# A change to a kernel

A Trainium2 kernel in raw Bass. Each change is traced through the code before it is run; then its result is given, and at the end why.

## The inputs

The reference program's inputs, by name, type and shape:

~~~text
L0_attn_x: float32 [16, 256, 128]
L0_attn_wq: float32 [128, 128]
L0_attn_bq: float32 [128]
L0_attn_wk: float32 [128, 128]
L0_attn_bk: float32 [128]
L0_attn_wv: float32 [128, 128]
L0_attn_bv: float32 [128]
L0_attn_wo: float32 [128, 128]
L0_attn_bo: float32 [128]
L0_attn_wi1: float32 [64, 128]
L0_attn_bi1: float32 [64]
L0_attn_wi2: float32 [1, 64]
L0_attn_bi2: float32 [1]
L0_ffn_wg: float32 [128, 8]
L0_ffn_w1: float32 [8, 128, 256]
L0_ffn_w3: float32 [8, 128, 256]
L0_ffn_w2: float32 [8, 256, 128]
L1_attn_w_qkv: float32 [128, 3072]
L1_attn_w_out: float32 [1024, 128]
L1_ffn_gate_w: float32 [8, 128]
L1_ffn_w_up: float32 [8, 256, 128]
L1_ffn_w_down: float32 [8, 128, 256]
L1_ffn_expert_bias: float32 [8]
L2_attn_Wq: float32 [128, 128]
L2_attn_Wk: float32 [128, 128]
L2_attn_Wv: float32 [128, 128]
L2_attn_Wqkv: float32 [384, 128]
L2_attn_bqkv: float32 [384]
L2_attn_Wop: float32 [32, 128]
L2_attn_W2: float32 [1, 32]
L2_attn_b2: float32 [1]
L2_ffn_w1_w: float32 [512, 128]
L2_ffn_w1_s: float32 [512]
L2_ffn_w2_w: float32 [512, 128]
L2_ffn_w2_s: float32 [512]
L2_ffn_h1_w: float32 [512, 512]
L2_ffn_h1_s: float32 [512]
L2_ffn_h2_w: float32 [512, 512]
L2_ffn_h2_s: float32 [512]
L2_ffn_w3_w: float32 [128, 512]
L2_ffn_w3_s: float32 [128]
L3_attn_Wq: float32 [128, 1024]
L3_attn_Wk: float32 [128, 1024]
L3_attn_Wv: float32 [128, 1024]
L3_attn_Wo: float32 [1024, 128]
L3_attn_bo: float32 [128]
L3_ffn_kernel: float32 [128, 128]
L3_ffn_bias: float32 [128]
L3_ffn_a: float32 [128, 16]
L3_ffn_b: float32 [16, 128]
~~~

## The kernel

This version passes the check below. Parts that the changes do not touch are left out, as marked.

~~~python
import numpy as np
import concourse.bass as bass
from concourse import mybir
from contextlib import ExitStack
B, S, D = 16, 256, 128
TILES = B * S // 128
PASSES = B // 2
H0, HD0 = 16, 8
KEEP = int(S * 0.3)
E0, CAP, HID0 = 8, 512, 256
ROW = D + E0
HEADS, HD = 16, 64
# ... lines 13 to 20 left out
PACKS = {
    "const": [("ident", 128), ("blockones", 128), ("lowerblk", 128), ("dist", 256), ("iota", 128),
              ("tileno", 256), ("pidx", 1), ("tri", 512), ("headmask", 4), ("vsel", 512), ("bits", 45), ("tri8", 64), ("win", G2)],
    "l0": [("wqT", 128), ("wkT", 128), ("wvT", 128), ("woT", 128), ("wi1T", 64), ("wi2rep", 128),
           ("bq", 1), ("bk", 1), ("bv", 1), ("bi1", 1), ("bi2", 1), ("bo", 128), ("wg", 32)],
    "f0": [("w1", E0 * HID0), ("w3", E0 * HID0), ("w2", E0 * HID0)],
    "l1": [("wv", 1024), ("wout", 1024), ("up", E1 * HID1), ("down", E1 * HID1), ("gw", E1), ("eb", E1)],
    "l2": [("wq", 128), ("wqkv", 384), ("wop", 128), ("w2c", 1), ("b2", 1), ("bq", 1), ("bk", 1), ("bv", 1),
           ("w1", HID2), ("w2", HID2), ("h1", C2 * HID2), ("h2", C2 * HID2), ("w3", HID2),
           ("s1", C2), ("s2", C2), ("hs1", C2), ("hs2", C2), ("s3", 128)],
    "l3": [("wv", 1024), ("wout", 1024), ("kernel", 128), ("bias", 128), ("bo", 128), ("aT", 128), ("b", 128)],
    "qk1": [("wq", 1024), ("wk", 1024)],
    "qk3": [("wq", 1024), ("wk", 1024)],
    "masks": [("m1", 384), ("m3", 384)],
}
LOADS = (("const",), ("l0",), ("f0",), ("l1",), ("l2", "l3"), ("qk1", "qk3", "masks"))
def width(pack):
    return sum(n for _, n in PACKS[pack])
class Sig:
    def __init__(self, nc, ctx, name, n, ahead=0, early=0, after=None):
        self.s = after.s if after else ctx.enter_context(nc.semaphore(name))
        self.n, self.ahead, self.early, self.base = n, ahead, early, after.end() if after else n
    def at(self, i, k):
# ... lines 44 to 48 left out
def program(nc, ins, out):
# ... lines 50 to 52 left out
    with ctx:
# ... lines 54 to 73 left out
        def sem(name):
            return ctx.enter_context(nc.semaphore(name))
# ... lines 76 to 81 left out
        x_t = sb("x_sb", (TILES + 4) * D)
        x_sb = x_t[:, :].rearrange("p (t d) -> p t d", d=D)
        regions = {p: sb("w_" + p, width(p)) for p in ("const", "l0", "f0", "l1", "l2")}
        regions["l3"] = regions["f0"]
        W = {p: views(regions[p], p) for p in ("const", "l0", "f0", "l1", "l2", "l3")}
        qk_t = sb("qk", 4 * HEADS * HD)
        qk_raw = {"qk1": qk_t[:, 0:2 * HEADS * HD], "qk3": qk_t[:, 2 * HEADS * HD:]}
# ... lines 89 to 96 left out
        C = W["const"]
# ... lines 98 to 113 left out
        w_in, w_all = {}, {}
        for packs in LOADS:
            for p in packs:
                w_in[p], w_all[p] = (sem("in_" + "_".join(packs)) if p == packs[0] else w_in[packs[0]]), 16 * len(packs)
        phase_end = sem("phase_end")
        weights_split, qk_rest, weights_rest = sem("weights_split"), sem("qk_rest"), sem("weights_rest")
        stored = sem("stored")
        rows_d = nc.dram_tensor("normed_rows", (B * S, ROW), F32, kind="Internal").ap()
        res_d = nc.dram_tensor("residual", (B * S, D), F32, kind="Internal").ap()
        acc_d = nc.dram_tensor("even_experts", (B * S, D), F32, kind="Internal").ap()
        rows_v, res_v, acc_v = (d.rearrange("(t p) c -> p t c", p=128) for d in (rows_d, res_d, acc_d))
        rows_out = sem("rows_out")
# ... lines 126 to 143 left out
        def need(eng, s, n):
            if n > 0:
                eng.wait_ge(s, n)
        u32 = lambda ap: ap.bitcast(U32)
# ... lines 148 to 154 stand in the diff
        scratch_b = top[0]
        rows_at = top[0]
        rows_all = carve(TILES * D)
        carve(E0 * CT * ROW - TILES * D)
        xg_cols = work[:, rows_at:rows_at + E0 * CT * ROW]
        xg = xg_cols.rearrange("p (t c) -> p t c", c=ROW)
        SPLIT1_AT = 19000 - 2 * HEADS * HD
        xnT_at = top[0]
        xnT_all = carve(TILES * D)
        scT = carve(2, 128)
        idx = carve(E0 * CT).bitcast(U32)
# ... lines 166 to 170 left out
        eq8 = carve(256 * CT).bitcast(BF16).rearrange("p (j a c) -> p j a c", a=2, c=CT)
        lo16 = carve(128).bitcast(BF16).rearrange("p (i b e) -> p i b e", b=B, e=E0)
        lists16 = carve(256 * CT * 2).bitcast(BF16).rearrange("p (j a k w) -> p j a k w", a=2, k=CT, w=2)
        lists_rhs = lists16.rearrange("p (i b e) a k w -> p i b e a (k w)", b=B, e=E0)
# ... lines 175 to 177 left out
        oh = [fresh[:, n * E0 * 32:(n + 1) * E0 * 32].bitcast(BF16).rearrange("p (e s) -> p e s", s=64) for n in range(OH_BUFS)]
        in_l2 = arena(regions["l2"], width("l2"))
# ... lines 180 to 183 left out
        in_l1 = arena(regions["l1"], width("l1"))
# ... lines 185 to 189 left out
        lg_all, ex_all, sc_nat = in_l1(TILES, E0), in_l1(TILES, E0), in_l1(2, B, E0)
# ... lines 191 to 197 left out
        slots = in_l1(E0 * CT * 2)
# ... lines 199 to 202 left out
        LISTS = PS[7][:, 384:384 + E0 * CT * 2]
        SCORES = PS_all[:, 0:2048].rearrange("p (g c) -> p g c", c=512)[:, :, 0:GROUP * KEEP].rearrange("p g (h k) -> p g h k", k=KEEP)
        x_part = [sem(f"x_in{c}") for c in range(4)]
        ident_in = sem("ident_in")
        g_set, d_set, g_stat, g_agg, g_var, g_pow = sem("g_set"), sem("d_set"), sem("g_stat"), sem("g_agg"), sem("g_var"), sem("g_pow")
        g_xn, g_tr, g_xT, g_lg, g_lgT, g_lgn, g_h, g_hd, g_im, g_row = (sem("g_" + n) for n in (
            "normed", "turned", "turned_out", "logits", "logits_out", "logits_turned", "hidden", "hidden_out", "importance", "importance_out"))
        g_sm, g_ex, g_sct, g_bv = sem("g_softmax"), sem("g_exps"), sem("g_scores_turned"), sem("g_bias")
        g_own, g_ownc, g_xnp, g_id = sem("g_own_turned"), sem("g_own_out"), sem("g_normed_pool"), sem("g_ident16")
        a_order = sem("a_order")
        a_sel, a_A, a_qe, a_xse, a_B, a_kse, a_kb, a_va, a_vbe = (sem("a_" + n) for n in (
            "kept", "queries_kept", "queries_out", "kept_out", "values_keys", "keys_out", "key_blocks", "values_out", "value_blocks"))
        a_s, a_sub, a_exp, a_pt, a_pte, a_o, a_nrm, a_out, a_x, a_bias = (sem("a_" + n) for n in (
            "scores", "shifted", "exps", "turned", "turned_out", "heads", "normed", "output", "added", "biased"))
        a_find, a_dec = sem("a_find"), sem("a_decided")
        b_list, b_oh, b_ohu, b_idx, b_pos = sem("b_list"), sem("b_onehot"), sem("b_onehot_used"), sem("b_idx"), sem("b_pos")
        b_got = [sem(f"b_got{e}") for e in range(3)]
        b_zero, b_words = sem("b_zero"), sem("b_list_words")
        def sp_load(sp):
            for s in sigs:
                sp.sem_inc(s.s, s.n)
            xv = ins["x"].rearrange("b (i p) d -> p (b i) d", p=128)
            sp.dma_start(x_sb[:, 0:8, :], xv[:, 0:8, :]).then_inc(x_part[0], 16)
            sp.dma_start(regions["const"][:, 0:128], ins["const"][:, 0:128]).then_inc(ident_in, 16)
            sp.dma_start(x_sb[:, 8:16, :], xv[:, 8:16, :]).then_inc(x_part[1], 16)
            sp.dma_start(regions["l0"][:, :], ins["l0"]).then_inc(w_in["l0"], 16)
            for c in (2, 3):
                sp.dma_start(x_sb[:, 8 * c:8 * c + 8, :], xv[:, 8 * c:8 * c + 8, :]).then_inc(x_part[c], 16)
            sp.dma_start(regions["const"][:, 128:], ins["const"][:, 128:]).then_inc(w_in["const"], 16)
            sp.dma_start(regions["f0"][:, :], ins["f0"]).then_inc(w_in["f0"], 16)
        def sp_rows(sp):
            sp.wait_ge(g_xn, TILES // 4)
            sp.wait_ge(g_xnp, 4)
            sp.dma_start(rows_v[:, :, 0:D], xn_all[:, :, :]).then_inc(rows_out, 16)
            sp.wait_ge(g_sm, 8)
            for n in range(2):
                sp.dma_start(rows_v.rearrange("p (b i) c -> p i b c", i=2)[:, n, :, D:ROW], sc_nat[:, n, :, :]).then_inc(rows_out, 16)
            sp.wait_ge(rows_out, 48)
            sp.wait_ge(g_set, 3)
            for k in range(TILES // 4):
                sp.dma_start(acc_v[:, 4 * k:4 * k + 4, :], x_sb[:, TILES:, :]).then_inc(b_zero, 16)
            sp.wait_ge(b_zero, 16 * TILES // 4)
        def pool_layer0(pool):
            pool.memset(half[:, :], -0.5).then_inc(g_set, 1)
            pool.memset(one[:, :], 1.0).then_inc(g_set, 1)
            pool.memset(x_sb[:, TILES:, :], 0.0).then_inc(g_set, 1)
            pool.wait_ge(g_set, 3)
            for c in range(4):
# ... lines 251 to 253 left out
                for t in range(8 * c + 5, 8 * c + 8):
                    last = pool.tensor_scalar(xn_all[:, t, :], x_sb[:, t, :], mv_all[:, t, 0:1], rstd_all[:, t:t + 1], ALU.subtract, ALU.mult)
                last.then_inc(g_xnp, 1)
            def key_blocks(c):
                pool.wait_ge(a_kse, c + 1)
                need(pool, a_s, 2 * (c - 1))
                pool.tensor_tensor(kblk[c % 2], spread(kselT[c % 2].unsqueeze(1), 4, KEEP),
                                   spread(C["headmask"].unsqueeze(2), 4, KEEP), ALU.mult).then_inc(a_kb, 1)
            def value_blocks(c):
                pool.wait_ge(a_va, c + 1)
                need(pool, a_o, c - 2)
                pool.tensor_tensor(vblk[c % 3][0:KEEP], vals[c % 2][0:KEEP].unsqueeze(1).to_broadcast([KEEP, 4, 128]),
                                   C["vsel"][0:KEEP, :].rearrange("p (j d) -> p j d", d=128), ALU.mult).then_inc(a_vbe, 1)
            def list_words():
                pool.wait_ge(b_list, 4)
                for a in range(2):
# ... lines 270 to 275 stand in the diff
            pool.wait_ge(w_in["const"], 16)
            key_blocks(0)
            value_blocks(0)
            pool.wait_ge(g_bv, 3)
            pool.wait_ge(g_xn, TILES // 4)
            for t in range(B):
                if t + 1 < B:
                    key_blocks(t + 1)
                    value_blocks(t + 1)
# ... lines 285 to 297 stand in the diff
            def rows_turned_out(h):
                act.wait_ge(g_tr, h + 1)
                act.activation(xnT_all[:, 512 * h:512 * h + 512], PS[h % 2][:, :], ACT.Copy).then_inc(g_xT, 1)
# ... lines 301 to 314 left out
            act.wait_ge(w_in["l0"], 16)
# ... lines 316 to 333 left out
            def queries_kept_out(c):
# ... lines 335 to 337 left out
                need(act, a_s, 2 * (c - 1))
# ... lines 339 to 349 left out
            def turned_out(c, groups):
                for j in groups:
                    act.wait_ge(a_pt, 8 * c + j + 1)
                    if j == 0:
                        need(act, a_o, c)
# ... lines 355 to 359 left out
            for t in range(B):
                if t + 1 < B:
# ... lines 362 to 366 left out
                if t + 1 < B:
# ... lines 368 to 371 left out
        def dve_layer0(dve):
            L = W["l0"]
            k = [0]
            def link(ins):
                k[0] += 1
                ins.then_inc(a_order, 1)
                dve.wait_ge(a_order, k[0])
            def normed(c):
                dve.wait_ge(g_pow, c + 1)
                for t in range(8 * c, 8 * c + 5):
                    last = dve.tensor_scalar(xn_all[:, t, :], x_sb[:, t, :], mv_all[:, t, 0:1], rstd_all[:, t:t + 1], ALU.subtract, ALU.mult)
# ... lines 383 to 397 left out
            def shifted(c, q):
                dve.wait_ge(a_s, 2 * c + q + 1)
# ... lines 400 to 415 left out
            def decide(r):
# ... lines 417 to 423 left out
                dve.sem_inc(a_dec, 1)
# ... lines 425 to 432 left out
            def list_chosen():
# ... lines 434 to 437 left out
                dve.sem_inc(a_dec, 1)
# ... lines 439 to 443 left out
            def list_places():
# ... lines 445 to 447 left out
                dve.sem_inc(a_dec, 1)
# ... lines 449 to 451 left out
            def list_rows():
# ... lines 453 to 458 left out
                link(dve.scalar_tensor_tensor(lo16.rearrange("p i b e -> p (i b e)"), hi, -64.0, pos, ALU.mult, ALU.add))
                for a in range(2):
                    link(dve.tensor_tensor(eq8[:, :, a, :], spread(hi.unsqueeze(2), 256, CT),
                                           spread(C["iota"][:, 0:2 * CT].rearrange("p (c a) -> p a c", a=2)[:, a, :].unsqueeze(1), 256, CT), ALU.is_equal))
                dve.sem_inc(b_list, 1)
            def list_sum(m):
                if m % 2:
                    dve.wait_ge(a_A, OH_FROM + (m + 1) // 2 + 2)
                    dve.wait_ge(a_qe, OH_FROM + (m + 1) // 2 + 2)
                else:
                    dve.wait_ge(a_B, OH_FROM + m // 2 + 2)
                    dve.wait_ge(a_va, OH_FROM + m // 2 + 2)
                if m == 0:
                    link(dve.tensor_copy(slots, LISTS))
                else:
                    link(dve.tensor_tensor(slots, slots, LISTS, ALU.add))
                dve.sem_inc(a_dec, 1)
            def list_index():
                sums = slots.rearrange("p (j w) -> p j w", w=2)
                dve.scalar_tensor_tensor(idx, sums[:, :, 0], 128.0, sums[:, :, 1], ALU.mult, ALU.add).then_inc(b_idx, 1)
            def heads_normed(c):
                dve.wait_ge(a_o, c + 1)
# ... lines 481 to 483 left out
            def added(c):
# ... lines 485 to 487 left out
                dve.tensor_tensor(x_sb[:, tt, :], x_sb[:, tt, :], PS[6][:, 256:512].rearrange("p (t d) -> p t d", d=D), ALU.add).then_inc(a_x, 1)
# ... lines 489 to 491 left out
            for c in range(4):
                dve.wait_ge(x_part[c], 16)
                for t in range(8 * c, 8 * c + 8):
                    dve.bn_stats(st_all[:, t, :], x_sb[:, t, :]).then_inc(g_stat, 1)
# ... lines 496 to 501 left out
                dve.tensor_scalar(ve_all[:, 8 * c:8 * c + 8], mv_all[:, 8 * c:8 * c + 8, 1], EPS, None, ALU.add).then_inc(g_var, 1)
            dve.wait_ge(w_in["l0"], 16)
            dve.tensor_copy(bvrep, spread(L["bv"], 128)).then_inc(g_bv, 1)
            normed(3)
            dve.wait_ge(w_in["const"], 16)
# ... lines 507 to 514 left out
            for n in range(2):
                logits = PS[n].rearrange("p (c g e) -> p c g e", g=4, e=32)[:, :, :, 0:E0]
# ... lines 517 to 520 left out
                dve.tensor_tensor(halves(lg_all, n).rearrange("p (g c) e -> p c g e", c=4), logits, spread(mx.unsqueeze(3), 4, 4, E0),
# ... lines 522 to 525 left out
            dve.tensor_reduce(sm_all, ex_all, AX, ALU.add).then_inc(g_sm, 1)
# ... lines 527 to 529 left out
            for n in range(2):
                dve.tensor_tensor(sc_nat[:, n, :, :], ex_all.rearrange("p (b i) e -> p i b e", i=2)[:, n, :, :],
                                  spread(rc_all.rearrange("p (b i) -> p i b", i=2)[:, n, :].unsqueeze(2), B, E0),
                                  ALU.mult).then_inc(g_sm, 1)
            dve.wait_ge(g_ownc, 2)
            for t in range(B):
                shifted(t, 0)
                if t == 0:
                    dve.wait_ge(g_bv, 2)
                    dve.tensor_tensor(bo_eff, PS[6][:, 256:384], L["bo"], ALU.add).then_inc(g_bv, 1)
# ... lines 540 to 543 left out
                if 0 <= 2 * t - 1 < ROUNDS:
                    decide(2 * t - 1)
                if 2 * t < ROUNDS:
                    count(2 * t)
                if t == LIST_STEP:
# ... lines 549 to 559 stand in the diff
                    added(t - 2)
                if t + 2 < B:
                    keep(t + 2, 0)
                    keep(t + 2, 1)
                if 2 * t < ROUNDS:
                    decide(2 * t)
                if 2 * t + 1 < ROUNDS:
# ... lines 567 to 577 stand in the diff
            L = W["l0"]
            def turn(h):
                pe.wait_ge(g_xn, h + 1)
                need(pe, g_xnp, (h + 1) // 2)
                need(pe, g_xT, h - 1)
                for n in range(4):
                    last = pe.transpose(PS[h % 2][:, n * 128:(n + 1) * 128], xn_all[:, 4 * h + n, :], ident)
                last.then_inc(g_tr, 1)
# ... lines 586 to 619 left out
            def onehot_rows(m):
                if m == 0:
                    pe.wait_ge(b_words, 1)
                pe.matmul(LISTS, zero16, zero16[:, 0:E0 * CT * 2], start=True, stop=False, skip_group_check=True)
                for n in range(OH_EACH * m, OH_EACH * (m + 1)):
                    i, b = n % 2, n // 2
                    pe.wait_ge(b_oh, n + 1)
                    for e in range(E0):
                        for a in range(2):
                            last = pe.matmul(LISTS[64 * a:64 * a + 64, e * CT * 2:(e + 1) * CT * 2], oh[n % OH_BUFS][:, e, :], lists_rhs[:, i, b, e, a, :],
                                             start=False, stop=False, skip_group_check=True)
                    last.then_inc(b_ohu, 1)
                pe.matmul(LISTS, zero16, zero16[:, 0:E0 * CT * 2], start=False, stop=True, skip_group_check=True)
            def queries_kept(c):
                step = c - 1
# ... lines 635 to 637 left out
                if 0 <= 2 * step - 1:
                    need(pe, a_dec, 2 * step - 1 if 2 * step - 1 <= ROUNDS else (ROUNDS + 1 if step == LIST_STEP + 1 else ROUNDS + 2))
                if 0 <= 2 * step - 1 < ROUNDS:
                    counts(2 * step - 1)
# ... lines 642 to 648 stand in the diff
                for n in range(2):
                    last = pe.matmul(PS[7][:, 256:256 + KEEP], xn_all[:, 2 * c + n, :], sel[c % 2][:, n, :], start=(n == 0), stop=(n == 1),
                                     skip_group_check=True)
                last.then_inc(a_A, 1)
            def values_keys(c):
                step = c - 1
                pe.wait_ge(a_xse, c + 1)
                pe.wait_ge(a_qe, c + 1)
                if step > 0:
                    need(pe, a_dec, 2 * step if 2 * step <= ROUNDS else (ROUNDS if step == LIST_STEP else ROUNDS + 2))
                if step >= 0 and 2 * step < ROUNDS:
                    counts(2 * step)
                if step == LIST_STEP:
# ... lines 662 to 670 stand in the diff
            def scores(c, q):
                if q == 0:
                    pe.wait_ge(a_kb, c + 1)
                    pe.wait_ge(a_qe, c + 1)
# ... lines 675 to 681 left out
                last.then_inc(a_s, 1)
            def weights_turned(c, groups):
                pe.wait_ge(a_exp, 2 * c + 2)
                for j in groups:
                    need(pe, a_pte, 8 * c + j - 1)
                    if c == LIST_STEP + 1 and j == 0:
                        pe.wait_ge(b_pos, 2)
                    for h in range(2):
                        for q in range(2):
                            last = pe.transpose(PS[4 + j % 2][0:KEEP, h * 256 + q * 128:h * 256 + (q + 1) * 128], P0[c % 2][q][:, 2 * j + h, :], ident)
                    last.then_inc(a_pt, 1)
            def heads(c):
# ... lines 694 to 702 left out
                last.then_inc(a_o, 1)
            def output(c):
                pe.wait_ge(a_nrm, c + 1)
                for n in range(2):
                    last = pe.matmul(PS[6][:, 256 + n * 128:256 + (n + 1) * 128], oT0[c % 2][:, n * 128:(n + 1) * 128], L["woT"], start=True, stop=True,
                                     skip_group_check=True)
                last.then_inc(a_out, 1)
            pe.wait_ge(ident_in, 16)
            pe.wait_ge(w_in["l0"], 16)
            turn(0)
            turn(1)
            hidden(0)
            turn(2)
            importance(0)
            turn(3)
            hidden(1)
            logits(0)
            turn(4)
            own(0, PS[7])
            importance(1)
            turn(5)
            hidden(2)
            turn(6)
            importance(2)
            turn(7)
# ... lines 728 to 732 left out
            pe.wait_ge(w_in["const"], 16)
# ... lines 734 to 737 left out
            for t in range(B):
# ... lines 739 to 742 left out
                if t + 1 < B:
# ... lines 744 to 752 left out
                if t:
                    weights_turned(t - 1, range(0, 4))
                scores(t, 1)
                if t >= 2:
                    output(t - 2)
                if t:
                    weights_turned(t - 1, range(4, 8))
                if t + 1 < B:
# ... lines 761 to 769 left out
            experts_pe(pe, weights_turned, heads, output)
        slot = lambda e, t: bass.IndirectOffsetOnAxis(ap=idx[:, CT * e + t:CT * e + t + 1], axis=0)
        in_xn, in_xnT = arena(work[:, 0:scratch_b], scratch_b), arena(work[:, xnT_at:xnT_at + TILES * D], TILES * D)
        xs = [in_xn(CT, D) for _ in range(2)]
        xeT = [in_xn(512) for _ in range(2)]
        sa = [in_xn(512) for _ in range(2)]
        y = [in_xn(CT, D) for _ in range(2)]
        hh = [in_xnT(2, 512) for _ in range(2)]
# ... lines 778 to 783 stand in the diff
        WIDE = HEADS * HD
        raw1 = views(qk_raw["qk1"], "qk1")
        qk_hi1, wv_hi1 = rounded("l1_qk_hi", "work", SPLIT1_AT, 2, WIDE), rounded("l1_wv_hi", "values1", 0, WIDE)
# ... lines 787 to 789 left out
        L1 = W["l1"]
        def experts_dve(dve, heads_normed, added):
            def scaled(e):
                dve.wait_ge(b_got[e % 3], 16 * CT * (e // 3 + 1))
                if e >= 2:
                    dve.wait_ge(b_tr, e - 1)
                for t in range(CT):
                    r = xg[:, CT * e + t, :]
                    last = dve.tensor_scalar(xs[e % 2][:, t, :], r[:, 0:D], r[:, D + e:D + e + 1], None, ALU.mult)
                last.then_inc(b_xs, 1)
# ... lines 800 to 807 left out
            def out_(e):
                dve.wait_ge(b_dn, e + 1)
                if e >= 2:
# ... lines 811 to 820 stand in the diff
            for e in range(1, E0):
                if e + 1 < E0:
                    scaled(e + 1)
# ... lines 824 to 831 left out
                    dve.wait_ge(weights_split, 3)
                    dve.tensor_tensor(wv_lo1, L1["wv"], wv_hi1.bitcast(F32), ALU.subtract).then_inc(weights_rest, 1)
            out_(E0 - 1)
# ... lines 835 to 845 stand in the diff
                if e == 1:
                    pool.wait_ge(b_acc, 16)
                pool.wait_ge(b_y, e + 1)
                if e >= 2:
# ... lines 850 to 865 stand in the diff
            sp.wait_ge(b_added[1], 16 * CT * E0 // 2)
            sp.wait_ge(b_acc, 16)
            for c in range(4):
                sp.dma_start(x_sb[:, 8 * c:8 * c + 8, :], res_v[:, 8 * c:8 * c + 8, :]).then_inc(x_back[c], 16)
        def experts_act(act, turned_out):
# ... lines 871 to 876 left out
            turned_out(B - 1, range(8))
            evac(1)
            for e in range(E0):
                if 0 < e and e + 1 < E0:
# ... lines 881 to 887 left out
                if e == 4:
                    act.wait_ge(w_in["qk1"], w_all["qk1"])
                    act.activation(qk_hi1[:, 0, :], raw1["wq"], ACT.Copy, scale=HD ** -0.5).then_inc(weights_split, 1)
# ... lines 891 to 898 stand in the diff
                act.activation(mask[:, :], views(masks_raw, "masks")[m], ACT.Copy)
        def experts_pe(pe, weights_turned, heads, output):
            F = W["f0"]
            def turn(e):
                pe.wait_ge(b_xs, e + 1)
                if e >= 2:
                    pe.wait_ge(b_xe, e - 1)
                for t in range(CT):
                    last = pe.transpose(PS[e % 2][:, t * 128:(t + 1) * 128], xs[e % 2][:, t, :], ident)
                last.then_inc(b_tr, 1)
# ... lines 909 to 918 left out
            def down(e):
                pe.wait_ge(b_g, 2 * e + 2)
                if e >= 2:
                    pe.wait_ge(b_y, e - 1)
                for t in range(CT):
                    for c in range(2):
# ... lines 925 to 941 stand in the diff
                up(e)
                if e == 1:
                    pe.wait_ge(a_x, B)
                down(e - 1)
            down(E0 - 1)
# ... lines 947 to 956 left out
        def attention(name, layer, qk, mask, pack, phase, last_layer):
# ... lines 958 to 962 left out
            xnc, st, mv, ve, rstd = carve(2, D), carve(2, 6), carve(2, 2), carve(2), carve(2)
# ... lines 964 to 968 left out
            raw = views(qk_raw[qk], qk)
# ... lines 970 to 1042 left out
            else:
                ln_b, pre_q = sig("biased", 2, 2), sem("pre_q")
            w_hi, w_lo, w_rest = 4 * (layer == 3), 2 * (layer == 3), 2 * (layer == 3)
            def pe_(pe):
                pe.wait_ge(w_in[pack], w_all[pack])
                if last_layer:
                    pe.matmul(PS[2][:, 0:128], L["aT"][0:16, :], L["b"][0:16, :], start=True, stop=True)
                def turn():
                    for t in range(2):
                        mm = pe.transpose(side[:, t * 128:(t + 1) * 128], xnc[:, t, :], ident)
                    return mm
# ... lines 1054 to 1068 left out
                def output(n):
                    for j in range(HEADS // 2):
                        for t in range(2):
                            mm = pe.matmul(side[:, t * 128:(t + 1) * 128], ot[n][:, j, t * 128:(t + 1) * 128],
                                           L["wout"][:, j * 128:(j + 1) * 128], start=(j == 0 and t == 0),
                                           stop=(moe and j == HEADS // 2 - 1), skip_group_check=True)
                    if last_layer:
                        for t in range(2):
                            mm = pe.matmul(side[:, t * 128:(t + 1) * 128], xnT[n][:, t * 128:(t + 1) * 128], w_eff,
                                           start=False, stop=True, skip_group_check=True)
                    return mm
# ... lines 1080 to 1105 left out
                def step(i, s, least):
# ... lines 1107 to 1170 left out
                turn().then_inc(full_("t"), 1)
# ... lines 1172 to 1180 left out
            def act_(act):
                if last_layer:
                    act.wait_ge(w_in[qk], w_all[qk])
                    act.activation(qk_hi[:, 0, :], raw["wq"], ACT.Copy, scale=HD ** -0.5).then_inc(weights_split, 1)
                    act.activation(qk_hi[:, 1, :], raw["wk"], ACT.Copy).then_inc(weights_split, 1)
                    act.wait_ge(w_in[pack], w_all[pack])
# ... lines 1187 to 1192 left out
                def step(i, s, least):
# ... lines 1194 to 1228 left out
            def dve_(dve):
                k = [0]
                def mark(ins):
                    k[0] += 1
                    ins.then_inc(dv.s, 1)
# ... lines 1234 to 1247 left out
                def normed(tile):
                    for t in range(2):
                        ins = dve.tensor_scalar(xnc[:, t, :], x_sb[:, tile + t, :], mv[:, t, 0:1], rstd[:, t:t + 1], ALU.subtract, ALU.mult)
                    ins.then_inc(ln_x.s, 1)
                def rest(p):
                    dve.tensor_tensor(x_lo[p], xnT[p], x_hi[p].bitcast(F32), ALU.subtract).then_inc(x_s.s, 1)
                if last_layer:
                    dve.wait_ge(w_in[pack], w_all[pack])
# ... lines 1256 to 1261 left out
                    dve.tensor_scalar(w_eff, L["kernel"], scl[:, 1:2], 1.5 * 2 ** 23, ALU.mult, ALU.add).then_inc(pre_q, 1)
# ... lines 1263 to 1266 left out
                    dve.tensor_tensor(brow, L["bias"], L["bo"], ALU.add).then_inc(pre_q, 1)
# ... lines 1268 to 1280 left out
                if last_layer:
                    dve.tensor_tensor(w_eff, w_eff, PS[2][:, 0:128], ALU.add).then_inc(pre_q, 1)
                    dve.wait_ge(pre_q, 9)
                LN = ((0, 10, 4), (1, NP + 2, 6))
                def step(i, s, least):
# ... lines 1286 to 1316 left out
                    for at, kind, n in MISC:
# ... lines 1318 to 1327 left out
                        if kind == "g":
                            w = wt2[n % 2]
                            dve.wait_ge(*read(i, kind, n))
                            mark(dve.tensor_scalar(sg, ex, 1.0, None, ALU.add)); settle(i)
                            mark(dve.reciprocal(sg, sg)); settle(i)
                            mark(dve.tensor_tensor(bi, sg, spread(L["eb"].unsqueeze(1), 2, E1), ALU.add)); settle(i)
# ... lines 1334 to 1338 left out
                            mark(dve.tensor_tensor(cgt, cgt, ceq, ALU.add)); settle(i)
                            mark(dve.tensor_reduce(rk, sq(cgt), AX, ALU.add)); settle(i)
# ... lines 1341 to 1344 left out
                    if moe and u >= least:
# ... lines 1346 to 1349 left out
                        for t in range(2):
                            row_ = x_sb[:, 4 * i + 2 * (u // E1) + t, :]
                            ins = dve.scalar_tensor_tensor(row_, PS[7][:, t * 128:(t + 1) * 128], w[:, t, e:e + 1], row_, ALU.mult, ALU.add)
                        ins.then_inc(f_x.s, 1)
                    for at, kind, n in MISC:
                        if at == s and kind == "o" and not least:
# ... lines 1356 to 1361 left out
                            dve.tensor_tensor(x_sb[:, tt, :], x_sb[:, tt, :], side.rearrange("p (t d) -> p t d", d=D),
                                              ALU.add).then_inc(empty_(kind), 1)
                for s in range(NP, NP + FIRST):
                    step(-1, s, NP)
# ... lines 1366 to 1368 left out
                for i in range(PASSES):
                    k[0] = 0
                    for s in STEPS:
                        step(i, s, 0)
                    assert k[0] == dv.n, (k[0], dv.n)
            def pool_(pool):
# ... lines 1375 to 1380 left out
                def bias(tile):
                    tt = bass.ds(tile, 2)
                    return pool.tensor_tensor(x_sb[:, tt, :], x_sb[:, tt, :], spread(brow.unsqueeze(1), 2, D), ALU.add)
# ... lines 1384 to 1391 left out
                def step(i, s, least):
                    j = s - 2
                    if j >= least:
                        for g in (2 * j, 2 * j + 1):
                            pool.wait_ge(s_rc.s, s_rc.at(i, g))
                            for q, cols in enumerate((Q0, Q1)):
                                w = pr[g % 4][:, cols]
                                ins = pool.tensor_tensor(w, w, spread(rc[:, g % 4, q:q + 1], w.shape[1]), ALU.mult)
                            ins.then_inc(s_nm.s, 1)
# ... lines 1401 to 1412 left out
                for s in range(NP, NP + FIRST):
                    step(-1, s, NP)
                for i in range(PASSES):
                    for s in STEPS:
                        step(i, s, 0)
# ... lines 1418 to 1423 stand in the diff
            act_prog.append(act_)
            dve_prog.append(dve_)
            pool_prog.append(pool_)
            sp_prog.append(sp_)
        attention("l1", 1, "qk1", mask1, "l1", 2, False)
        def layer2():
            L = W["l2"]
            top[0] = 0
            xnc, st, mv, ve, rstd = carve(4, D), carve(4, 6), carve(4, 2), carve(4), carve(4)
# ... lines 1433 to 1445 left out
            h_at = {w: sum(n for _, n in PACKS["l2"][:[m for m, _ in PACKS["l2"]].index(w)]) for w in ("h1", "h2")}
            hi_w = [rounded(f"hi_{w}", "w_l1", (1 + n) * C2 * HID2, C2 * HID2) for n, w in enumerate(h_at)]
            lo_w = [rounded(f"lo_{w}", "w_l2", h_at[w], C2 * HID2) for w in h_at]
            hi_0, lo_0 = rounded("hi_h0", "w_f0", width("l3"), C2, 512), rounded("lo_h0", "work", h_start, C2, 512)
# ... lines 1450 to 1456 left out
            d_f, d_e, o_f, o_e = (sig("l2_" + n, 1) for n in ("reach", "reach_out", "output", "added"))
# ... lines 1458 to 1461 left out
            mb_s, s_f, s_mx, s_ex, s_rc, s_nm = (sig("l2_" + n, 2) for n in ("masks", "scores", "maxima", "exps", "sums", "weights"))
# ... lines 1463 to 1465 left out
            pre, pre_k = sem("l2_pre"), sem("l2_pre_k")
            def pe_(pe):
                pe.wait_ge(w_in["l2"], w_all["l2"])
                pe.matmul(PS[0][:, 0:1], L["wop"][0:32, :], L["w2c"][0:32, :], start=True, stop=True).then_inc(pre, 1)
                def turn():
                    for t in range(4):
                        mm = pe.transpose(PS[4][:, t * 128:(t + 1) * 128], xnc[:, t, :], ident)
                    mm.then_inc(m_f.s, 1)
                pe.wait_ge(ln_x.s, ln_x.before(0))
                turn()
# ... lines 1476 to 1660 left out
            def dve_(dve):
                k = [0]
                def mark(ins):
                    k[0] += 1
                    ins.then_inc(dv.s, 1)
# ... lines 1666 to 1689 left out
                dve.wait_ge(w_in["l2"], w_all["l2"])
# ... lines 1691 to 1694 left out
                dve.tensor_tensor(w3, w3, spread(L["s3"].unsqueeze(1), C2, D), ALU.mult).then_inc(pre, 1)
# ... lines 1696 to 1699 left out
                with dve.Fori(0, PASSES) as i:
# ... lines 1701 to 1712 left out
                    def masks(p):
# ... lines 1714 to 1721 left out
                    dve.tensor_scalar(qT, PS[4][:, :], L["bq"], 2.0 / S ** 0.5, ALU.add, ALU.mult).then_inc(m_e.s, 1)
# ... lines 1723 to 1767 left out
                    dve.tensor_tensor(x_sb[:, tt, :], x_sb[:, tt, :], PS[2][:, :].rearrange("p (t d) -> p t d", d=D), ALU.add).then_inc(o_e.s, 1)
# ... lines 1769 to 1791 left out
        def sp_store(sp):
            sp.wait_ge(phase_end, 4 * (len(pe_prog)))
            sp.dma_start(out_v, x_sb[:, 0:TILES, :]).then_inc(stored, 16)
# ... lines 1795 to 1817 left out
def lay_out(a):
# ... lines 1819 to 1847 left out
    l0 = {k + "T": a["L0_attn_" + k].T for k in ("wq", "wk", "wv", "wo", "wi1")}
    l0 |= {"wi2rep": np.tile(np.repeat(a["L0_attn_wi2"].T, 128, axis=1), (2, 1)), "bi1": np.tile(a["L0_attn_bi1"].reshape(-1, 1), (2, 1)),
           "bi2": rows(a["L0_attn_bi2"]), "bo": rows(a["L0_attn_bo"]), "wg": np.pad(a["L0_ffn_wg"], ((0, 0), (0, 32 - E0)))}
    l0 |= {k: col(a["L0_attn_" + k]) for k in ("bq", "bk", "bv")}
    f0 = {k: a["L0_ffn_" + k].transpose(1, 0, 2).reshape(128, -1) for k in ("w1", "w3")}
    f0["w2"] = chunks(a["L0_ffn_w2"].reshape(-1, D))
    l1 = {"wv": a["L1_attn_w_qkv"][:, 2048:], "wout": chunks(a["L1_attn_w_out"]),
# ... lines 1855 to 1861 left out
    def masks(ok):
        m = np.where(ok, 0.0, MASKED)
        return np.concatenate([m[128:, :], m[:128, :128]], axis=1)
    qk1 = {"wq": a["L1_attn_w_qkv"][:, :1024], "wk": a["L1_attn_w_qkv"][:, 1024:2048]}
    qk3 = {"wq": a["L3_attn_Wq"], "wk": a["L3_attn_Wk"]}
    both = {"m1": masks(ok1), "m3": masks(causal)}
    bqkv = a["L2_attn_bqkv"]
    l2 = {"wq": a["L2_attn_Wq"].T, "wqkv": a["L2_attn_Wqkv"].T, "wop": pad(a["L2_attn_Wop"]), "w2c": col(a["L2_attn_W2"]),
# ... lines 1870 to 1873 left out
    l3 = {"wv": a["L3_attn_Wv"], "wout": chunks(a["L3_attn_Wo"]), "kernel": a["L3_ffn_kernel"], "bias": rows(a["L3_ffn_bias"]),
# ... lines 1875 to 1881 left out
def kernel(**inputs):
# ... lines 1883 to 1886 left out
    ins = {n: nc.dram_tensor(f"in_{n}", v.shape, mybir.dt.float32, kind="ExternalInput").ap() for n, v in arrays.items()}
# ... lines 1888 to 1891 left out
~~~

## The check

Each version is built for the chip and then run in the instruction-level simulator with its race detector on. The run must end, and the outputs must be finite and agree with the reference within bounds. A version can fail by a data race, a semaphore race, a deadlock, NaN or inf, wrong values, a read of memory that it has not written, or a refusal by the build. The simulator fills memory that was never written with NaN and refuses most reads of bytes that still belong to an earlier tile.

## Change 1, to the kernel above

~~~diff
--- before.py
+++ after.py
@@ -148,7 +148,7 @@
         CT = CAP // 128
         ROUNDS = 15
         LIST_STEP = 8
-        OH_FROM, OH_EACH, OH_BUFS = 10, 4, 8
+        OH_FROM, OH_STEPS, OH_EACH, OH_BUFS = 10, 2, 8, 8
         GROUP = H0 // 4
         top[0] = 0
         xn_all = carve(TILES, D)
@@ -270,6 +270,11 @@
                     pool.tensor_tensor(lists16[:, :, a, :, 0], eq8[:, :, a, :], spread(C["tileno"].unsqueeze(2), 256, CT), ALU.mult)
                     last = pool.tensor_scalar(lists16[:, :, a, :, 1], eq8[:, :, a, :], C["pidx"], None, ALU.mult)
                 last.then_inc(b_words, 1)
+            def gathered(e):
+                if e >= 3:
+                    pool.wait_ge(b_got[e % 3], 16 * CT * (e // 3))
+                for t in range(CT):
+                    pool.indirect_dma_start(xg[:, CT * e + t, :], None, rows_d, slot(e, t)).then_inc(b_got[e % 3], 16)
             def biased(c):
                 tt = slice(2 * c, 2 * c + 2)
                 pool.tensor_tensor(x_sb[:, tt, :], x_sb[:, tt, :], spread(bo_eff.unsqueeze(1), 2, D), ALU.add).then_inc(a_bias, 1)
@@ -285,13 +290,16 @@
                 biased(t)
                 if t == LIST_STEP + 1:
                     list_words()
-            pool.wait_ge(b_idx, 1)
-            pool.wait_ge(rows_out, 48)
-            for e in range(E0):
-                if e >= 3:
-                    pool.wait_ge(b_got[e % 3], 16 * CT * (e // 3))
-                for t in range(CT):
-                    pool.indirect_dma_start(xg[:, CT * e + t, :], None, rows_d, slot(e, t)).then_inc(b_got[e % 3], 16)
+                if t == OH_FROM + OH_STEPS:
+                    pool.wait_ge(b_idx, 1)
+                    pool.wait_ge(rows_out, 48)
+                if t >= OH_FROM + OH_STEPS:
+                    gathered(2 * (t - OH_FROM - OH_STEPS))
+                    if t + 1 < B:
+                        pool.wait_ge(a_s, 2 * t + 3)
+                    else:
+                        pool.wait_ge(a_o, B - 1)
+                    gathered(2 * (t - OH_FROM - OH_STEPS) + 1)
             experts_pool(pool)
         def act_layer0(act):
             L = W["l0"]
@@ -549,11 +557,11 @@
                     list_equal()
                 if t == LIST_STEP + 1:
                     list_places()
-                if OH_FROM < t <= OH_FROM + 4:
+                if OH_FROM < t <= OH_FROM + OH_STEPS:
                     list_sum(2 * (t - OH_FROM) - 1)
-                if t == OH_FROM + 4:
+                if t == OH_FROM + OH_STEPS:
                     list_index()
-                if OH_FROM <= t < OH_FROM + 4:
+                if OH_FROM <= t < OH_FROM + OH_STEPS:
                     onehots(2 * (t - OH_FROM))
                 shifted(t, 1)
                 if t >= 2:
@@ -567,11 +575,11 @@
                     count(2 * t + 1)
                 if t == LIST_STEP:
                     list_chosen()
-                if OH_FROM <= t < OH_FROM + 4:
+                if OH_FROM <= t < OH_FROM + OH_STEPS:
                     list_sum(2 * (t - OH_FROM))
                 if t == LIST_STEP + 1:
                     list_rows()
-                if OH_FROM <= t < OH_FROM + 4:
+                if OH_FROM <= t < OH_FROM + OH_STEPS:
                     onehots(2 * (t - OH_FROM) + 1)
             experts_dve(dve, heads_normed, added)
         def pe_layer0(pe):
@@ -642,7 +650,7 @@
                 if step == LIST_STEP + 1:
                     pe.wait_ge(b_list, 2)
                     pe.matmul(PS[7][:, 500:501], C["lowerblk"], total, start=True, stop=True, skip_group_check=True)
-                if OH_FROM < step <= OH_FROM + 4:
+                if OH_FROM < step <= OH_FROM + OH_STEPS:
                     pe.wait_ge(a_dec, ROUNDS + 2 + 2 * (step - OH_FROM) - 1)
                     onehot_rows(2 * (step - OH_FROM) - 1)
                 pe.matmul(PS[7][:, 0:256], L["wqT"], xnT_all[:, 256 * c:256 * c + 256], start=True, stop=True, skip_group_check=True)
@@ -662,9 +670,9 @@
                     pe.wait_ge(b_list, 1)
                     pe.matmul(PS[7][:, 500:501], C["blockones"], ngt, start=True, stop=True, skip_group_check=True)
                     pe.matmul(PS[7][:, 501:502], C["lowerblk"], eqn, start=True, stop=True, skip_group_check=True)
-                if OH_FROM <= step <= OH_FROM + 4:
+                if OH_FROM <= step <= OH_FROM + OH_STEPS:
                     pe.wait_ge(a_dec, ROUNDS + 2 + 2 * (step - OH_FROM))
-                if OH_FROM <= step < OH_FROM + 4:
+                if OH_FROM <= step < OH_FROM + OH_STEPS:
                     onehot_rows(2 * (step - OH_FROM))
                 pe.matmul(PS[7][0:KEEP, 0:128], xselT[c % 2], L["wvT"], start=True, stop=True, skip_group_check=True)
                 pe.matmul(PS[7][:, 128:128 + KEEP], L["wkT"], xselT[c % 2], start=True, stop=True, skip_group_check=True).then_inc(a_B, 1)
@@ -778,6 +786,7 @@
         acc_back = xg_cols[:, 0:TILES * D]
         b_acc, acc_in, x_sum = sem("b_acc"), sem("even_experts_in"), sem("x_sum")
         x_back = [sem(f"x_back{c}") for c in range(4)]
+        l1_half = sem("in_l1_half")
         b_added = [sem("b_added_even"), sem("b_added_odd")]
         b_xs, b_tr, b_xe, b_up, b_sa, b_g, b_dn, b_y = (sem("b_" + n) for n in ("scaled", "turned", "turned_out", "up", "silu", "gated", "down", "y"))
         masks_raw = regions["l2"][:, 0:width("masks")]
@@ -811,10 +820,10 @@
                     dve.wait_ge(b_added[e % 2], 16 * CT * (e // 2))
                 dve.tensor_copy(y[e % 2].rearrange("p t d -> p (t d)"), PS[6 + e % 2][:, :]).then_inc(b_y, 1)
             dve.wait_ge(a_A, B)
+            scaled(0)
             heads_normed(B - 2)
-            scaled(0)
+            scaled(1)
             added(B - 2)
-            scaled(1)
             heads_normed(B - 1)
             gated(0)
             added(B - 1)
@@ -835,11 +844,11 @@
             dve.wait_ge(weights_split, 4)
             dve.tensor_tensor(up_lo1, L1["up"], up_hi1.bitcast(F32), ALU.subtract).then_inc(weights_rest, 1)
             dve.wait_ge(acc_in, 16)
-            for c in (0, 1, 2):
+            for c in range(4):
                 dve.wait_ge(x_back[c], 16)
                 dve.tensor_tensor(x_sb[:, 8 * c:8 * c + 8, :], x_sb[:, 8 * c:8 * c + 8, :],
                                   acc_back[:, 1024 * c:1024 * c + 1024].rearrange("p (t d) -> p t d", d=D), ALU.add).then_inc(x_sum, 1)
-            dve.wait_ge(x_sum, 3)
+            dve.wait_ge(x_sum, 4)
         def experts_pool(pool):
             pool.wait_ge(b_zero, 16 * TILES // 4)
             for e in range(E0):
@@ -850,16 +859,17 @@
                     pool.wait_ge(b_added[e % 2], 16 * CT * (e // 2))
                 for t in range(CT):
                     pool.indirect_dma_start(res_d if e % 2 else acc_d, slot(e, t), y[e % 2][:, t, :], None, compute_op=ALU.add).then_inc(b_added[e % 2], 16)
-            pool.wait_ge(acc_in, 16)
-            pool.wait_ge(x_back[3], 16)
-            pool.tensor_tensor(x_sb[:, 24:32, :], x_sb[:, 24:32, :], acc_back[:, 3072:4096].rearrange("p (t d) -> p t d", d=D), ALU.add)
         def sp_ffn0(sp):
             sp.wait_ge(a_x, B)
             sp.dma_start(res_v, x_sb[:, 0:TILES, :]).then_inc(b_acc, 16)
+            sp.wait_ge(b_y, 1)
             sp.dma_start(qk_raw["qk1"], ins["qk1"]).then_inc(w_in["qk1"], 16)
-            sp.dma_start(regions["l1"][:, :], ins["l1"]).then_inc(w_in["l1"], 16)
+            sp.wait_ge(b_y, 2)
+            sp.dma_start(regions["l1"][:, 0:width("l1") // 2], ins["l1"][:, 0:width("l1") // 2]).then_inc(l1_half, 16)
+            sp.wait_ge(b_y, 4)
+            sp.dma_start(regions["l1"][:, width("l1") // 2:], ins["l1"][:, width("l1") // 2:]).then_inc(w_in["l1"], 16)
             sp.dma_start(masks_raw, ins["masks"]).then_inc(w_in["masks"], 16)
-            sp.dma_start(qk_raw["qk3"], ins["qk3"]).then_inc(w_in["qk3"], 16)
+            sp.wait_ge(l1_half, 16)
             sp.wait_ge(b_xs, E0)
             sp.wait_ge(b_added[0], 16 * CT * E0 // 2)
             sp.dma_start(acc_back.rearrange("p (t d) -> p t d", d=D), acc_v).then_inc(acc_in, 16)
@@ -891,8 +901,9 @@
                 if e == 5:
                     act.activation(qk_hi1[:, 1, :], raw1["wk"], ACT.Copy).then_inc(weights_split, 1)
                 if e == 6:
-                    act.wait_ge(w_in["l1"], w_all["l1"])
+                    act.wait_ge(l1_half, 16)
                     act.activation(wv_hi1, L1["wv"], ACT.Copy).then_inc(weights_split, 1)
+            act.wait_ge(w_in["l1"], w_all["l1"])
             act.activation(up_hi1, L1["up"], ACT.Copy).then_inc(weights_split, 1)
             act.wait_ge(w_in["masks"], w_all["masks"])
             for mask, m in ((mask1, "m1"), (mask3, "m3")):
@@ -925,17 +936,18 @@
                         last = pe.matmul(PS[6 + e % 2][:, t * 128:(t + 1) * 128], hh[e % 2][:, c, t * 128:(t + 1) * 128],
                                          F["w2"][:, (2 * e + c) * D:(2 * e + c + 1) * D], start=(c == 0), stop=(c == 1))
                 last.then_inc(b_dn, 1)
-            output(B - 2)
             pe.wait_ge(a_sub, 2 * B)
             turn(0)
-            weights_turned(B - 1, range(8))
+            weights_turned(B - 1, range(4))
+            output(B - 2)
+            weights_turned(B - 1, range(4, 8))
+            turn(1)
             heads(B - 1)
-            turn(1)
             pe.wait_ge(w_in["f0"], w_all["f0"])
             up(0)
             output(B - 1)
             pe.wait_ge(a_va, B)
-            pe.wait_ge(a_dec, ROUNDS + 10)
+            pe.wait_ge(a_dec, ROUNDS + 2 + 2 * OH_STEPS)
             for e in range(1, E0):
                 if e + 1 < E0:
                     turn(e + 1)
@@ -1418,6 +1430,7 @@
             def sp_(sp):
                 if layer == 1:
                     sp.wait_ge(phase_end, 4 * (phase - 1))
+                    sp.dma_start(qk_raw["qk3"], ins["qk3"]).then_inc(w_in["qk3"], 16)
                     sp.dma_start(regions["l2"][:, :], ins["l2"]).then_inc(w_in["l2"], 16)
                     sp.dma_start(regions["l3"][:, 0:width("l3")], ins["l3"]).then_inc(w_in["l3"], 16)
             pe_prog.append(pe_)
~~~

### Trace

1. Hunks in order.
- Constants: `OH_STEPS` = 2 is new, `OH_EACH` goes 4 to 8, `OH_BUFS` stays 8.
- Pool: `gathered(e)` moves into the attention loop at t = 12..15, two per step. It touches `xg`, `idx`, `rows_d`, `b_got`, `a_s`, `a_o`.
- DVE and PE list steps: bounds become `OH_FROM + OH_STEPS`. They touch `LISTS` in PS[7], `slots`, `a_dec`, `b_idx`.
- New semaphore `l1_half`.
- DVE start of the experts: `scaled(0)` and `scaled(1)` move earlier.
- Final sum: DVE takes all four chunks, and the Pool chunk goes.
- `sp_ffn0`: loads are held by `b_y`, l1 is split in two, and the qk3 load leaves.
- ACT: `l1_half` for `wv`, `w_in["l1"]` before `up`.
- PE: order of `turn`, `weights_turned`, `output`; the `a_dec` constant changes.
- `sp_` of layer 1: the qk3 load now stands after `phase_end`.

2. Are all one-hots still made? There are 2·B = 32 tiles. Four calls (m = 0..3) of 8 give 32. For m = 0, n runs 0..7; for m = 3, 24..31, so b = n // 2 ends at 15. The count matches.

3. Does `a_dec` agree? `decide` gives 15, `list_chosen` 16, `list_places` 17, and `list_sum(0..3)` gives 18..21.
- PE at step 10 in `values_keys(11)` waits 17 and issues rows(0).
- At step 11, `queries_kept(12)` waits 15+2+2−1 = 18 for rows(1), and `values_keys(12)` waits 19 for rows(2).
- At step 12, `queries_kept(13)` waits 20 for rows(3), and `values_keys(13)` waits 21.
- The last wait is `ROUNDS + 2 + 2 * OH_STEPS` = 21, equal to the total.

4. Does each sum read finished rows? `list_sum(0)` waits `a_B` 12, which is `values_keys(11)` and holds rows(0). `list_sum(1)` waits `a_A` 13, `queries_kept(12)`. `list_sum(3)` waits `a_A` 14, `queries_kept(13)`. Each matches its row call, and PE does not write PS[7] again until the `a_dec` value that follows.

5. Can an `oh` buffer be refilled while PE reads it? The body of `onehots` is left out. On DVE, `onehots(1)` follows `list_sum(0)`, which has waited for rows(0); `onehots(2)` follows `list_sum(1)`. All 8 buffers are free each time.

6. Could Pool block the attention it feeds? At t = 12 it has already done `key_blocks(13)`, `value_blocks(13)` and `biased(12)`. It then waits `b_idx` 1, from `list_index` at DVE t = 12, which needs only `queries_kept(13)` and its evacuation. Next is `a_s` 27, which is `scores(13, 0)`; its visible need from Pool is `a_kb` 14, already given. At t = 14 the wait is 31, after `key_blocks(15)`. At t = 15 it is `a_o` 15, `heads(14)`. No visible cycle here.

7. Are the `b_got` waits unambiguous? `gathered(3)` waits `b_got[0]` 64 and `gathered(6)` waits 128, so only one group of four DMAs is in flight on each semaphore. `scaled(0)` waits 64 and `scaled(3)` waits 128. The Trainium skill's DMA page warns that DMAs in flight which share a semaphore can meet an intermediate count; here each wait asks for the full count of every DMA issued so far.

8. Does the earlier gather overwrite live bytes? `xg` lies over `rows_all`, whose readers are in left-out lines. `gathered(0)` covers columns 0..543, `gathered(7)` 3808..4351. The printed lines do not decide it, so it stays open.

9. Does the new DVE/PE order lock? PE: `turn(0)` needs `b_xs` 1, from `scaled(0)`, which needs only `gathered(0)`. `output(14)` needs `a_nrm` 15, from `heads_normed(14)` straight after it. `turn(1)` needs `scaled(1)`, placed before `added(14)`. `heads(15)` comes last. The order is consistent, and `turn` writes PS[0] and PS[1] only after `a_sub` reaches 32.

10. Final sum: four chunks, four increments, `dve.wait_ge(x_sum, 4)`. Each chunk waits its own `x_back[c]`, and `acc_in` comes first. Counts agree.

11. The l1 split: `wv` is the first 1024 columns, and half the width is at least 1024 because `wv` and `wout` together are 2048. So `l1_half` covers `wv`. `up_hi1` follows both waits on ACT. The loads wait `b_y` 1, 2 and 4, given by `out_(0)`, `out_(1)` and `out_(3)`, all reachable early.

12. What does the qk3 move do to the counts? `LOADS` has the group `("qk1", "qk3", "masks")`. The loop gives `w_in[p]` = `sem("in_qk1_qk3_masks")` for all three and `w_all[p]` = `16 * len(packs)` = 48. `LOADS` is not in the diff. The visible increments are 16 each from the qk1, masks and qk3 loads: exactly 48 before the change, all issued by `sp_ffn0`.

13. The waits on it. In the experts' ACT loop, `if e == 4: act.wait_ge(w_in["qk1"], w_all["qk1"])` asks for 48. After the change `sp_ffn0` gives 16 (qk1, after `b_y` 1) and 16 (masks, after `b_y` 4): at most 32. The third 16 comes from `sp.dma_start(qk_raw["qk3"], ...)` behind `sp.wait_ge(phase_end, 4 * (phase - 1))`, with phase = 2, so `phase_end` must reach 4.

14. Can `phase_end` reach 4 without ACT? The lines that increment it are left out. The wait of 4 per phase fits one increment each from PE, ACT, DVE and Pool. ACT is held at e = 4 in layer 0. Without ACT the others also stop: `dve.wait_ge(weights_split, 3)` and `dve.wait_ge(weights_split, 4)` stand in the DVE expert code, and those increments come from ACT activations after the held wait. DVE therefore cannot end layer 0 either, whatever ACT's own share.

15. Does SP stop even earlier? `sp.wait_ge(b_xs, E0)` and the `b_added` waits need all eight experts, whose evacuations ACT issues after e = 4. So SP does not leave `sp_ffn0`, and the qk3 load is never issued. The masks wait after ACT's loop asks for 48 as well.

16. Weighing: the circle is ACT at 48, needing the qk3 load on SP, needing SP past layer 0, needing ACT. It holds on every schedule, since 32 is the most the semaphore can reach. The open overlap of `xg` with `rows_all` is only a possibility. The forecast is a hang: ACT stops at expert 4 and the run never ends.

Verdict before the run: it deadlocks (chance of passing: 3 in 100).

### Result

The version deadlocked.

~~~text
DeadlockException: Deadlock detected!
simulate(): machine quiescent with 6 timeline(s) still parked — deadlock:
  Core 0: DVE waits for ACT, ACT waits for SP, SP waits for DVE.
  The program has branches, so an instruction said to be still to come may never run.
  Core 0: DVE is stuck at I-20907 (EventSemaphore, just before kernel.py:816): b_silu (Sem187) is 10 and must be >= 11. ACT I-15417 (Activation, kernel.py:897) would add 1, but comes 4 instructions after I-15411, where ACT is stuck; 5 more instructions would add to it.
  Core 0: ACT is stuck at I-15411 (Activation, kernel.py:900): in_qk1_qk3_masks (Sem105) is 32 and must be >= 48. SP I-177 (DMACopy, kernel.py:1433) would add 16, but comes 7 instructions after I-168, where SP is stuck.
  Core 0: SP is stuck at I-168 (EventSemaphore, just before kernel.py:875): b_scaled (Sem183) is 7 and must be >= 8. DVE I-20923 (TensorScalarPtr, kernel.py:807) would add 1, but comes 11 instructions after I-20907, where DVE is stuck.
  Core 0: PE is stuck at I-2734 (EventSemaphore, just before kernel.py:918): b_scaled (Sem183) is 7 and must be >= 8. DVE I-20923 (TensorScalarPtr, kernel.py:807) would add 1, but comes 11 instructions after I-20907, where DVE is stuck.
  Core 0: PL is stuck at I-28828 (EventSemaphore, just before kernel.py:861): b_y (Sem190) is 4 and must be >= 5. DVE I-20915 (TensorCopy, kernel.py:821) would add 1, but comes 5 instructions after I-20907, where DVE is stuck; 3 more instructions would add to it.
~~~

## Trying a fix

Steps 12, 13 and 16 found this fault: `in_qk1_qk3_masks` stops at 32 of 48, because the missing 16 is the qk3 copy in layer 1's `sp_`. A repair must regroup `LOADS`: qk3 fits with `l2` and `l3`, issued beside it, and needs no further semaphore.

~~~diff
--- before.py
+++ after.py
@@ -34,5 +34,5 @@
     "masks": [("m1", 384), ("m3", 384)],
 }
-LOADS = (("const",), ("l0",), ("f0",), ("l1",), ("l2", "l3"), ("qk1", "qk3", "masks"))
+LOADS = (("const",), ("l0",), ("f0",), ("l1",), ("l2", "l3", "qk3"), ("qk1", "masks"))
 def width(pack):
     return sum(n for _, n in PACKS[pack])
~~~

`w_all["qk1"]` becomes 32, the count the stalled run reached, so ACT passes expert 4. The `l2`, `l3` and `qk3` waits become 48, met by the three copies that `sp_` issues together; the printed waits take `w_all`. The open risks are the early gathers over `rows_all` and the split `l1` load, whose first half has its own semaphore. Both depend on left-out lines, so a hidden race remains possible. Chance of passing: 80 in 100.

The patched version passed the check.

The run confirms that the regrouped counts can be met, and the check found no second fault behind the deadlock. It was not run on a chip, and neither the early gathers nor the split `l1` load was tested alone.

The patch cures the fault and keeps the later qk3 load. "must regroup `LOADS`" is too strong: a separate semaphore for qk3 with its own wait count, and 32 as the count for qk1 and masks, would do. ACT's wait at expert 4 still includes masks; layer 2's wait gains qk3.

## Why change 1 failed

A wait for a group total can be met only if every load of the group can be issued without the waiting engine's later work; `16 * len(packs)` in the loop over `LOADS` sets that total. The passing kernel had the same wait, but `sp_ffn0` issued all three loads before `sp.wait_ge(b_xs, E0)`. A chip would hang too: the Trainium skill's DMA page has each load add 16, and no other load here supplies the rest.

The trace in hindsight. The forecast was right, by the real cause. Steps 12 and 13 decided it, and step 15 placed SP at `b_xs`, where the message has it.

Step 9 is false twice. "needs only `gathered(0)`": `scaled(0)` also stands behind `dve.wait_ge(a_A, B)`. "`heads(15)` comes last": `up(0)` and `output(B - 1)` follow it. Step 6 has the same slip: `list_index` at t = 12 also stands behind `shifted(12, 0)`, so it does not need "only" `queries_kept(13)`. In step 7 the wait of `scaled(0)` for 64 need not be "the full count of every DMA issued so far", since `gathered(3)` may already be issued on `b_got[0]`; it is safe because `gathered(3)` itself first waits for 64. In step 15 not all eight evacuations come after e = 4: `evac(1)` stands before ACT's loop. None of these touches the verdict.

Step 14 guessed one `phase_end` increment per engine; the circle did not need it. Steps 6, 8 and 15 touch left-out lines. The result shows `b_y` at 4, so the reordered start of the experts did run through. The `xg` overlap left open in step 8 stands unchanged in the patched version, which passed the check.

To carry over. When a load is moved later, look up every wait that counts its increment, those of the packs that share its semaphore included, and check that the load can still be issued without any work that comes after such a wait.
